# A change to a kernel

A Trainium2 kernel in raw Bass. Each change is traced through the code before it is run; then its result is given, and at the end why.

## The inputs

From the reference program:

~~~python
kernel_name = 'mk_recurrent_d1_jaxref_r8_604d7a'
~~~

The reference program's inputs, by name, type and shape:

~~~text
L0_attn_x: float32 [4, 1024, 128]
L0_attn_ln1_w: float32 [6, 128]
L0_attn_ln1_b: float32 [6, 128]
L0_attn_wq: float32 [6, 128, 128]
L0_attn_wk: float32 [6, 128, 128]
L0_attn_wv: float32 [6, 128, 128]
L0_attn_wo: float32 [6, 128, 128]
L0_attn_bo: float32 [6, 128]
L0_attn_ln2_w: float32 [6, 128]
L0_attn_ln2_b: float32 [6, 128]
L0_attn_w1: float32 [6, 128, 512]
L0_attn_w2: float32 [6, 512, 128]
L0_ffn_router_w: float32 [8, 128]
L0_ffn_router_b: float32 [8]
L0_ffn_expert_w: float32 [8, 128, 128]
L0_ffn_expert_b: float32 [8, 128]
~~~

## The kernel

This version passes the check below. Parts that the changes do not touch are left out, as marked.

~~~python
from contextlib import ExitStack
import concourse.bass as bass
from concourse import mybir
ALU = mybir.AluOpType
ACT = mybir.ActivationFunctionType
AX_X = mybir.AxisListType.X
F32 = mybir.dt.float32
F32R = mybir.dt.float32r
I32 = mybir.dt.int32
U32 = mybir.dt.uint32
BF16 = mybir.dt.bfloat16
EPS = 1e-5
SLOPE = 0.01
def build_program(nc, x_in, ln_params, wq, wk, wv, wo, bo, w1, w2, router_wT, router_b, expert_wT, expert_b, out):
    NBATCH, T, D = x_in.shape
    L = wq.shape[0]
    FF = w1.shape[2]
    E = router_wT.shape[1]
    H = 8
    DH = D // H
    P = 128
    NT = T // P
    HALF = T // 2
    NC = FF // P
    NF = 2 * NC
    assert NBATCH == 4 and D == P and NT == 8 and NC == 4 and E == 8
    with ExitStack() as ctx:
# ... lines 28 to 33 left out
        psT = ps("psT", [P, T])
        psM = ps("psM", [P, T])
        psY = ps("psY", [P, HALF])
        psS = ps("psS", [P, HALF])
        psH = ps("psH", [P, 2, HALF])
        xraw = sb("xraw", [P, NBATCH, T])
        X = sb("X", [P, NBATCH, T])
        gate = sb("gate", [P, NBATCH, T])
        wq_all = sb("wq_all", [P, L, D])
        wk_all = sb("wk_all", [P, L, D])
        wv_all = sb("wv_all", [P, L, D])
        wo_all = sb("wo_all", [P, L, D])
        w1_all = sb("w1_all", [P, L, FF])
        w2_all = sb("w2_all", [P, L, NC, D])
        lnp = sb("lnp", [P, 4, L])
        bo_row = sb("bo_row", [1, L, D])
# ... lines 50 to 67 left out
        xh1 = sb("xh1", [P, 2, T])
        xnT = sb("xnT", [P, T])
# ... lines 70 to 72 left out
        expk = sb("expk", [P, T])
        expkT = sb("expkT", [P, T])
        qmax = sb("qmax", [P, NT * H])
        qsum = sb("qsum", [P, NT * H])
        qrec = sb("qrec", [P, NT * H])
        qe = sb("qe", [P, T])
        qsm = sb("qsm", [P, T])
        qsmT = sb("qsmT", [P, T])
        gT = sb("gT", [P, D])
        ctxT = sb("ctxT", [P, D])
        mix = sb("mix", [P, D])
        bias = sb("bias", [P, L, D])
        xh2 = sb("xh2", [P, T])
        xn2 = sb("xn2", [P, T])
        xn2_hi = sb("xn2_hi", [P, 2, T], F32R)
        xn2_lo = sb("xn2_lo", [P, 2, T], F32R)
        hsl = sb("hsl", [P, 2, HALF])
        hid = sb("hid", [P, NC, HALF])
        Q = 32
        NQ = P // Q
        blocks1 = sb("blocks1", [P, T])
        turned1 = sb("turned1", [P, T])
        turn2 = sb("turn2", [P, 2, T])
# ... lines 96 to 101 stand in the diff
        SLOTS = TT + E
        GROUP = 4
        NGROUP = SLOTS // GROUP
        lg = sb("lg", [P, TT, E])
        lmax = sb("lmax", [P, TT])
        eq = sb("eq", [P, TT, E])
        lmax2 = sb("lmax2", [P, TT])
        le = sb("le", [P, TT, E])
        lsum = sb("lsum", [P, TT])
        top_weight = sb("top_weight", [P, TT])
        onehot = sb("onehot", [P, TT, E], BF16)
        earlier = sb("earlier", [P, P], BF16)
        earlier_f = sb("earlier_f", [P, P])
        every = sb("every", [P, P], BF16)
        ones256 = sb("ones256", [P, TT * E])
        tile_row = sb("tile_row", [P, SLOTS], I32)
        tile_row_f = sb("tile_row_f", [P, SLOTS])
        in_tile = sb("in_tile", [P, E, TT])
        running = sb("running", [P, E, TT])
        count = sb("count", [P, E])
        count_neg = sb("count_neg", [P, E], I32)
        pad_int = sb("pad_int", [P, E], I32)
        pad = sb("pad", [P, E])
# ... lines 125 to 133 left out
        expert_all = turn2[:, :, :].rearrange("p a (e c) -> p (a e) c", c=2 * D)
        zeros = blocks1
        xs_xsT = sb("xs_xsT", [P, 2, GROUP * P])
        xs = xs_xsT[:, 0, :].rearrange("p (g d) -> p g d", d=D)
        xsT = xs_xsT[:, 1, :]
        wb = sb("wb", [P, GROUP, 2 * D])
        ys = sb("ys", [P, GROUP, D])
        bvm = sb("bvm", [P, D])
        sorted_x = nc.dram_tensor("sorted_x", [SLOTS * P, D], F32).ap()
        sorted_y = nc.dram_tensor("sorted_y", [SLOTS * P, D], F32).ap()
        expert_rows = nc.dram_tensor("expert_rows", [E, P, 2 * D], F32).ap()
        WARM_UP = 64
        def expert_tokens(b):
            return (xs_xsT if b % 2 == 0 else wb)[:, :, :].rearrange("p a c -> p (a c)")
        FIRST = 11
        def group_of(s):
            return s - FIRST if 0 <= s - FIRST < NGROUP else None
        S = {}
        def sig(name):
            if name not in S:
                S[name] = sem(name)
            return S[name]
        def wait(eng, name, value):
            if isinstance(value, int) and value <= 0:
# ... lines 158 to 164 stand in the diff
        def pool_subtracts_maxima(n):
            return DIFF_FIRST <= n < DIFF_END
        def by_pool(n):
            return max(0, min(n, STATS_END) - STATS_FIRST)
        def by_vector2(n):
            return n - by_pool(n)
        def by_vector1(n):
            return turned_before1(n) - by_pool(n)
        def turned_before1(n):
# ... lines 174 to 179 stand in the diff
            return n < 2
        def bank_pair(a):
            return a[:, :, :].rearrange("p a t -> p (a t)")
        def attention_bank(n):
            return bank_pair(psH) if in_front(n) else psT[:, :]
        def there(n):
            return 0 <= n < ITEMS
        def parts(n):
            return xn2_hi[:, n % 2, :], xn2_lo[:, n % 2, :]
        def tile(a, t):
            return a[:, t * P:(t + 1) * P]
        def by_head(a):
            return a.rearrange("p (g d) -> p g d", d=DH)
        def over_head(a):
            return a.unsqueeze(2).broadcast_to([P, NT * H, DH])
        def xb(a, b, lo=0, n=T):
            return a[:, b, lo:lo + n]
        def param(k, n):
            return lnp[:, k, n // NBATCH:n // NBATCH + 1]
        def by_block(a):
            return a.rearrange("p (t i d) -> p i t d", i=NQ, d=Q)
        def by_tile(a):
            return a.rearrange("p (j t x) -> p t j x", j=NQ, x=Q)
        def natural(a):
            return a.rearrange("p (t j x) -> p t j x", j=NQ, x=Q)
        block = ctx.enter_context(nc.Block())
        @block.sync
        def _(sp):
            def zero_rows():
                sp.wait_ge(sig("zeros_ready"), 1)
                rows = sorted_x.rearrange("(p r) d -> p (r d)", p=P)
                for k in range(SLOTS // NT):
                    sp.dma_start(rows[:, k * T:(k + 1) * T], zeros[:, :]).then_inc(sig("rows_zeroed"), 16)
            def gather_expert_rows():
                sp.wait_ge(sig("expert_loaded"), 32)
                sp.dma_start(expert_rows.rearrange("e p c -> p e c"), expert_all[:, :, :]) \
                    .then_inc(sig("sorted_rows_out"), 16)
            def rows_of(a, g):
                return a.rearrange("(g s p) d -> p g s d", s=GROUP, p=P)[:, g, :, :]
            def load_group(g):
                sp.dma_start(xs[:, :, :], rows_of(sorted_x, g)).then_inc(sig("sorted_loaded"), 16)
                for k in range(GROUP):
                    e = sp.value_load(tile_expert[0:1, g * GROUP + k:g * GROUP + k + 1], min_val=0, max_val=E - 1)
                    sp.dma_start(wb[:, k, :], expert_rows[bass.ds(e, 1), :, :].rearrange("a p c -> p (a c)")) \
                        .then_inc(sig("sorted_loaded"), 16)
            def groups(s):
                g = group_of(s)
                if g is not None:
                    sp.wait_ge(sig("ys_ready"), g + 1)
                    sp.dma_start(rows_of(sorted_y, g), ys[:, :, :]).then_inc(sig("sorted_rows_out"), 16)
                g = group_of(s + 1)
                if g is not None:
                    if g == 0:
                        sp.wait_ge(sig("sorted_rows_out"), 16)
                        sp.wait_ge(sig("scattered"), 16 * TT)
                        sp.wait_ge(sig("tile_expert_ready"), 1)
                    load_group(g)
            def quadrants(dst, through, name):
# ... lines 238 to 261 stand in the diff
                    sp.dma_start(out[b].rearrange("(p t) d -> p (t d)", p=P), xraw[:, b, :]) \
                        .then_inc(sig("stored"), 16)
                for half in range(2):
                    sp.wait_ge(sig("last_out_ready"), half + 1)
                    cols = slice(half * HALF, (half + 1) * HALF)
                    sp.dma_start(out[NBATCH - 1].rearrange("(p t) d -> p (t d)", p=P)[:, cols],
                                 xraw[:, NBATCH - 1, cols]).then_inc(sig("stored"), 16)
                sp.wait_ge(sig("stored"), 16 * (NBATCH + 1))
            sp.dma_start(xraw[:, 0, :], x_in[0].rearrange("(p t) d -> p (t d)", p=P)) \
                .then_inc(sig("x_first_loaded"), 16)
            sp.dma_start(w1_all[:, 0, :], w1[0]).then_inc(sig("ffn_first_loaded"), 16)
            sp.dma_start(wk_all[:, 0, :], wk[0]).then_inc(sig("first_loaded"), 16)
            sp.dma_start(wq_all[:, 0, :], wq[0]).then_inc(sig("first_loaded"), 16)
            for b in range(1, NBATCH):
                sp.dma_start(xraw[:, b, :], x_in[b].rearrange("(p t) d -> p (t d)", p=P)) \
                    .then_inc(sig(f"x_loaded_{b}"), 16)
                if b == 1:
                    sp.dma_start(wv_all[:, 0, :], wv[0]).then_inc(sig("first_loaded"), 16)
                    sp.dma_start(wo_all[:, 0, :], wo[0]).then_inc(sig("first_loaded"), 16)
            sp.dma_start(w2_all[:, 0, :, :], w2[0].rearrange("(p c) d -> p c d", c=NC)) \
                .then_inc(sig("ffn_first_loaded"), 16)
            for dst, src in ((wk_all, wk), (wq_all, wq), (wv_all, wv), (wo_all, wo)):
                sp.dma_start(dst[:, 1:L, :], src[1:L].rearrange("l p d -> p l d")).then_inc(sig("attn_loaded"), 16)
            sp.dma_start(expert_all[:, :, 0:D], expert_wT).then_inc(sig("expert_loaded"), 16)
            sp.dma_start(expert_all[:, :, D:2 * D],
                         expert_b.rearrange("(a e) d -> a e d", a=1).broadcast_to([P, E, D])) \
                .then_inc(sig("expert_loaded"), 16)
# ... lines 289 to 317 stand in the diff
            def transposes(dst, src):
                for t in range(NT):
                    last = nc.tensor.transpose(tile(dst, t), tile(src, t), ident[:, :])
                return last
            def split_product(dst, hi_w, lo_w, hi_x, lo_x):
                nc.tensor.matmul(dst, hi_w, hi_x, start=True, stop=False)
                nc.tensor.matmul(dst, lo_w, hi_x, start=False, stop=False)
                return nc.tensor.matmul(dst, hi_w, lo_x, start=False, stop=True)
            def first_items_by_feature(b):
                pe.wait_ge(sig("xh1_ready"), xh1_parts(b))
                pe.wait_ge(sig("xh1_half_ready"), b + 1)
                wait(pe, "xnT_ready", b)
                wait(pe, "x1_added", b - 1)
                transposes(bank_pair(psH), xh1[:, b % 2, :]).then_inc(sig("t1_done"), 1)
            def normalised_tiles(b, half):
                pe.wait_ge(sig("x0_ready"), 2 * b + half + 1)
                if half == 0:
                    wait(pe, "lg_ready", b)
                else:
                    pe.wait_ge(sig("xn0T_ready"), 2 * b + 1)
                for t in range(4):
                    last = nc.tensor.transpose(tile(psY, t), xb(gate, b, (4 * half + t) * P, P), ident[:, :])
                last.then_inc(sig("t0_done"), 1)
            def logits(b):
                pe.wait_ge(sig("router_loaded"), 32)
                pe.wait_ge(sig("xn0T_ready"), 2 * b + 2)
                for t in range(NT):
                    last = nc.tensor.matmul(psY[:, t * E:(t + 1) * E], tile(expert_tokens(b), t), rwT[:, :],
                                            start=True, stop=True)
                last.then_inc(sig("logits_done"), 1)
# ... lines 348 to 356 left out
            def turn_rows(g):
                pe.wait_ge(sig("sorted_loaded"), 16 * (GROUP + 1) * (g + 1))
                pe.wait_ge(sig("mix_ready"), FIRST + g - 1)
                for k in range(GROUP):
                    last = nc.tensor.transpose(psS[:, k * P:(k + 1) * P], xs[:, k, :], ident[:, :])
                last.then_inc(sig("xs_turned"), 1)
            def apply_expert(g):
                pe.wait_ge(sig("xsT_ready"), g + 1)
                for k in range(GROUP):
                    last = nc.tensor.matmul(psS[:, k * P:(k + 1) * P], tile(xsT, k), wb[:, k, 0:D], start=True, stop=True)
                last.then_inc(sig("ys_done"), 1)
# ... lines 368 to 371 left out
            def value_bias(l):
# ... lines 373 to 377 left out
                wait(pe, "mix_ready", l)
                nc.tensor.matmul(psS[:, 0:1], wv_all[:, l, :], lnp[:, 1, l:l + 1], start=True, stop=True) \
                    .then_inc(sig("bv_done"), 1)
            def output_bias(l):
                pe.wait_ge(sig("bv_ready"), l + 1)
                nc.tensor.matmul(psS[:, 0:D], bvm[:, :], wo_all[:, l, :], start=True, stop=False)
                nc.tensor.matmul(psS[:, 0:D], eighths[0:1, :], bo_row[:, l, :], start=False, stop=True) \
                    .then_inc(sig("bias_done"), 1)
            def hidden(n, *chunks):
                if not there(n):
                    return
                for i in chunks:
# ... lines 390 to 397 left out
                    wait(pe, "hid_ready", NF * n + i - 1)
# ... lines 399 to 402 left out
            def output(n, *chunks):
                if not there(n):
                    return
                for i in chunks:
# ... lines 407 to 410 left out
                    if c == 0:
                        wait(pe, "y_added", 2 * n + i // NC)
                    for t in range(4):
                        last = nc.tensor.matmul(tile(psY, t), tile(hid[:, c, :], t), w2_all[:, n // NBATCH, c, :],
                                                start=(c == 0 and t == 0), stop=(c == NC - 1), skip_group_check=True)
                    last.then_inc(sig("y_done"), 1)
            def keys(n):
                if there(n):
                    pe.wait_ge(sig("xnT_ready"), n + 1)
                    if n > 0 and in_front(n - 1):
                        pe.wait_ge(sig("expkT_ready"), n)
                    else:
                        wait(pe, "x1_added", n)
                    for h in (0, 1):
                        last = nc.tensor.matmul(psT[:, h * HALF:(h + 1) * HALF], wk_all[:, n // NBATCH, :],
                                                xnT[:, h * HALF:(h + 1) * HALF], start=True, stop=True)
                    last.then_inc(sig("k_done"), 1)
            def queries(n):
                if there(n):
                    pe.wait_ge(sig("xnT_ready"), n + 1)
                    wait(pe, "q_turned", n)
                    if n == 3:
                        pe.wait_ge(sig("place_step"), 2)
                    for h in (0, 1):
                        last = nc.tensor.matmul(psM[:, h * HALF:(h + 1) * HALF], wq_all[:, n // NBATCH, :],
                                                xnT[:, h * HALF:(h + 1) * HALF], start=True, stop=True)
                    last.then_inc(sig("q_done"), 1)
# ... lines 438 to 454 stand in the diff
                if there(n):
                    pe.wait_ge(sig("gT_ready"), n + 1)
                    nc.tensor.matmul(psS[:, 0:D], wv_all[:, n // NBATCH, :], gT[:, :], start=True, stop=True) \
                        .then_inc(sig("ctx_done"), 1)
            def mixing(n):
                if there(n):
                    pe.wait_ge(sig("ctx_ready"), n + 1)
                    nc.tensor.matmul(psS[:, 0:D], ctxT[:, :], wo_all[:, n // NBATCH, :], start=True, stop=True) \
                        .then_inc(sig("mix_done"), 1)
            def attention(n):
# ... lines 465 to 472 stand in the diff
                    last.then_inc(sig("attn_done"), 1)
            def norm2_by_feature(n):
                if n == 0:
                    pe.wait_ge(sig("xh2_ready"), 4)
                    pe.wait_ge(sig("q_turned"), 3)
                else:
                    pe.wait_ge(sig("xh2_ready"), 4 * n + 2)
                    pe.wait_ge(sig("last_xh2_ready"), 1)
                    pe.wait_ge(sig("q_turned"), n + 1)
                transposes(psM, xh2).then_inc(sig("t2_done"), 1)
            warm_up()
            value_bias(0)
            first_items_by_feature(0)
            normalised_tiles(0, 0)
            output_bias(0)
            keys(0)
            queries(0)
            normalised_tiles(0, 1)
            first_items_by_feature(1)
            keys_by_token(0)
            logits(0)
            key_sums(0)
# ... lines 495 to 775 left out
        def _(act):
            def feature_major(b, half):
                act.wait_ge(sig("t0_done"), 2 * b + half + 1)
                wait(act, "logits_done", b - 1)
# ... lines 780 to 784 left out
            def rows_by_feature(g):
                act.wait_ge(sig("xs_turned"), g + 1)
                nc.scalar.activation(xsT[:, :], psS[:, :], ACT.Copy).then_inc(sig("xsT_ready"), 1)
# ... lines 788 to 790 left out
            def slope(n, *chunks):
                if there(n):
                    for i in chunks:
                        act.wait_ge(sig("h_done"), NF * n + i + 1)
                        wait(act, "hid_ready", NF * n + i - 1)
                        nc.scalar.activation(hsl[:, i % 2, :], psH[:, i % 2, :], ACT.Copy, scale=SLOPE) \
                            .then_inc(sig("hsl_ready"), 1)
            def norm1(n, part):
                if there(n):
                    wait(act, "g_done", n - 1)
                    if n < NBATCH:
                        act.wait_ge(sig("both_shift_ready"), n + 1)
                    else:
                        act.wait_ge(sig("ln1_shift"), turned_before1(n) + 1)
                        if n - 2 >= NBATCH:
                            act.wait_ge(sig("blocks1_ready"), turned_before1(n - 2) + 1)
                    for t in (2 * part, 2 * part + 1):
                        if n < NBATCH:
                            src, to, by = xraw, both_shift[:, n, t:t + 1], both_rstd[:, n, t:t + 1]
                        else:
                            src, to, by = X, shift[:, 0, t:t + 1], rstd[:, 0, t:t + 1]
                        last = nc.scalar.activation(tile(xh1[:, n % 2, :], t), xb(src, n % NBATCH, t * P, P),
                                                    ACT.Identity, bias=to, scale=by)
                    last.then_inc(sig("xh1_ready"), 1)
            def norm2(n, part):
                if there(n):
# ... lines 817 to 819 left out
                    wait(act, "blocks2_ready", turned_before2(n))
                    for t in (2 * part, 2 * part + 1):
                        last = nc.scalar.activation(tile(xh2, t), xb(X, n % NBATCH, t * P, P), ACT.Identity,
                                                    bias=shift[:, 1, t:t + 1], scale=rstd[:, 1, t:t + 1])
                    last.then_inc(sig("xh2_ready"), 1)
            def attention_input(n):
                if there(n):
                    wait(act, "k_done", n)
                    wait(act, "q_done", n)
                    if n < NBATCH:
                        act.wait_ge(sig("t1_done"), n + 1)
                        act.wait_ge(sig("param_loaded"), 16 * 2)
                        nc.scalar.activation(xnT[:, :], bank_pair(psH), ACT.Identity, bias=param(1, n),
                                             scale=param(0, n)).then_inc(sig("xnT_ready"), 1)
                    else:
                        act.wait_ge(sig("turned1_ready"), 16 * NQ * (turned_before1(n) + 1))
                        nc.scalar.activation(natural(xnT[:, :]), by_tile(turned1[:, :]), ACT.Identity,
                                             bias=param(1, n), scale=param(0, n)).then_inc(sig("xnT_ready"), 1)
            def hidden_input(n):
                if not there(n):
                    return
                wait(act, "xn2_lo_ready", 2 * n)
                if n == 0 or n == ITEMS - 1:
                    act.wait_ge(sig("t2_done"), 1 if n == 0 else 2)
                    nc.scalar.activation(xn2[:, :], psM[:, :], ACT.Identity, bias=param(3, n), scale=param(2, n)) \
                        .then_inc(sig("xn2_ready"), 1)
                else:
                    act.wait_ge(sig("turned2_ready"), 16 * NQ * (turned_before2(n) + 1))
                    nc.scalar.activation(natural(xn2[:, :]), by_tile(turned2), ACT.Identity, bias=param(3, n),
                                         scale=param(2, n)).then_inc(sig("xn2_ready"), 1)
                act.wait_ge(sig("xn2_ready"), n + 1)
                wait(act, "h_done", NF * (n - 1))
                nc.scalar.activation(parts(n)[0], xn2[:, :], ACT.Copy).then_inc(sig("xn2_hi_ready"), 1)
# ... lines 853 to 864 stand in the diff
                if there(n):
                    act.wait_ge(sig("qe_ready"), n + 1)
                    nc.scalar.activation(qe[:, :], qe[:, :], ACT.Exp).then_inc(sig("expq_ready"), 1)
            act.dma_start(rwT[:, :], router_wT).then_inc(sig("router_loaded"), 16)
            act.dma_start(lnp[:, :, :], ln_params).then_inc(sig("param_loaded"), 16)
            act.dma_start(bo_row[:, :, :], bo.rearrange("l (a d) -> a l d", a=1)).then_inc(sig("param_loaded"), 16)
            norm1(0, 0)
            norm1(0, 1)
            attention_input(0)
            act.dma_start(rb_bc[:, :], router_b.rearrange("(a e) -> a e", a=1).broadcast_to([P, E])) \
                .then_inc(sig("router_loaded"), 16)
            norm1(1, 0)
            norm1(1, 1)
            feature_major(0, 0)
            exp_keys(0)
            feature_major(0, 1)
            attention_input(1)
            keys_by_token(0)
            exp_queries(0)
            feature_major(1, 0)
            exp_keys(1)
            norm1(2, 0)
            feature_major(1, 1)
# ... lines 888 to 1042 left out
            def slot(s):
# ... lines 1044 to 1054 left out
                if s != ITEMS + 1:
                    norm2(s - 2, 2)
                exp_keys(s - 1)
                if s != ITEMS + 1:
# ... lines 1059 to 1115 left out
        def _(dve):
            def tile_statistics(norm, name, src, tiles=range(NT)):
                for t in tiles:
                    last = nc.vector.bn_stats(st[:, norm, t, :], src(t))
                last.then_inc(sig(name + "_st"), 1)
            def token_statistics(norm, name, st_count, count):
# ... lines 1122 to 1129 left out
                nc.vector.tensor_scalar(sdev[:, norm, :], sdev[:, norm, :], 1.0 / D, EPS, ALU.mult, ALU.add) \
# ... lines 1131 to 1134 left out
            def input_statistics(b):
# ... lines 1136 to 1140 left out
                for t in range(NT):
                    last = nc.vector.bn_stats(st[:, k, t, :], xb(xraw, b, t * P, P))
                last.then_inc(sig("in_st"), 1)
# ... lines 1144 to 1151 left out
                nc.vector.tensor_scalar(sdev[:, k, :], sdev[:, k, :], 1.0 / D, None, ALU.mult) \
# ... lines 1153 to 1159 left out
            def first_norm1_half(b):
                dve.wait_ge(sig("both_shift_ready"), b + 1)
                wait(dve, "g_done", b - 1)
                for t in range(NT // 2, NT):
                    last = nc.vector.tensor_scalar(tile(xh1[:, b % 2, :], t), xb(xraw, b, t * P, P),
                                                   both_rstd[:, b, t:t + 1], both_shift[:, b, t:t + 1],
                                                   ALU.mult, ALU.add)
                last.then_inc(sig("xh1_half_ready"), 1)
            def last_norm2_half():
                n = ITEMS - 1
                dve.wait_ge(sig("ln2_shift"), n + 1)
                dve.wait_ge(sig("blocks2_ready"), turned_before2(n))
                for t in range(NT // 2, NT):
                    last = nc.vector.tensor_scalar(tile(xh2, t), xb(X, n % NBATCH, t * P, P), rstd[:, 1, t:t + 1],
                                                   shift[:, 1, t:t + 1], ALU.mult, ALU.add)
                last.then_inc(sig("last_xh2_ready"), 1)
# ... lines 1176 to 1276 left out
            def expert_bias(g):
                dve.wait_ge(sig("ys_done"), g + 1)
                dve.wait_ge(sig("sorted_rows_out"), 16 * (g + 1))
                nc.vector.tensor_tensor(ys[:, :, :], psS[:, :].rearrange("p (k d) -> p k d", d=D), wb[:, :, D:2 * D],
# ... lines 1281 to 1283 left out
            def stage_w1(l):
                wait(dve, "h_done", NF * 4 * l)
# ... lines 1286 to 1291 left out
            def add_y(n, half):
                if there(n) and n < ITEMS - 1:
# ... lines 1294 to 1301 left out
            def gate_last():
# ... lines 1303 to 1305 left out
                dve.wait_ge(sig("xh2_ready"), 4 * (ITEMS - 1) + 2)
                nc.vector.tensor_tensor(X[:, b, :], gate[:, b, :], X[:, b, :], ALU.mult).then_inc(sig("gated"), 1)
            def last_output(half):
# ... lines 1309 to 1311 left out
                dve.wait_ge(sig("y_done"), NF * (ITEMS - 1) + NC * (half + 1))
                nc.vector.tensor_tensor(gate[:, b, cols], gate[:, b, cols], psY[:, :], ALU.mult) \
                    .then_inc(sig("y_added"), 1)
                dve.wait_ge(sig("y_added"), 2 * (ITEMS - 1) + half + 1)
                dve.wait_ge(sig("input_gated"), 1)
                nc.vector.tensor_tensor(xraw[:, b, cols], xraw[:, b, cols], gate[:, b, cols], ALU.add) \
                    .then_inc(sig("last_out_ready"), 1)
            def leaky(n, *chunks):
                if there(n):
                    for i in chunks:
                        dve.wait_ge(sig("hsl_ready"), NF * n + i + 1)
                        wait(dve, "y_done", NF * n + i - 3)
                        nc.vector.tensor_tensor(hid[:, i % NC, :], psH[:, i % 2, :], hsl[:, i % 2, :], ALU.max) \
                            .then_inc(sig("hid_ready"), 1)
            def add_attention(n):
                if there(n):
                    dve.wait_ge(sig("attn_done"), n + 1)
                    if n < NBATCH:
                        dve.wait_ge(sig("x0_ready"), 2 * n + 2)
# ... lines 1331 to 1333 left out
            def statistics2(n):
                if there(n):
                    dve.wait_ge(sig("x1_added"), n + 1)
                    wait(dve, "ln2_shift", n)
# ... lines 1338 to 1340 left out
            def statistics1(n, half):
                if there(n) and n >= NBATCH:
                    wait(dve, "y_added", 2 * (n - NBATCH) + half + 1)
                    wait(dve, "ln1_shift", turned_before1(n))
                    norm1_half(n % NBATCH, half)
            def variances1(n):
                if there(n) and n >= NBATCH:
                    k = turned_before1(n)
                    wait(dve, "ln1_shift", k)
                    if not pool_makes_statistics(n):
                        token_statistics(0, "ln1", 2 * k + 2, by_vector1(n) + 1)
            def blocks_of_norm1(n):
                if there(n) and n >= NBATCH:
                    k = turned_before1(n)
                    dve.wait_ge(sig("xh1_ready"), xh1_parts(n))
                    wait(dve, "through1_ready", 16 * k)
                    if k == 0:
                        dve.wait_ge(sig("rows_zeroed"), 16 * (SLOTS // NT))
                    nc.vector.transpose(blocks1[:, :], by_block(xh1[:, n % 2, :])).then_inc(sig("blocks1_ready"), 1)
            def blocks_of_norm2(n):
                if there(n) and 0 < n < ITEMS - 1:
                    k = turned_before2(n)
                    dve.wait_ge(sig("xh2_ready"), 4 * (n + 1))
                    wait(dve, "through2_ready", 16 * k)
# ... lines 1365 to 1370 stand in the diff
                    nc.vector.tensor_reduce(negkmax[:, n % 2:n % 2 + 1], psT[:, :], AX_X, ALU.max, negate=True) \
                        .then_inc(sig("negkmax_ready"), 1)
            def query_blocks(n):
                if there(n):
                    dve.wait_ge(sig("q_done"), n + 1)
                    wait(dve, "qsm_ready", n)
                    nc.vector.transpose(qe[:, :], psM[:, :]).then_inc(sig("q_turned"), 1)
            def query_maxima(n):
                if there(n):
                    dve.wait_ge(sig("q_turned"), n + 1)
                    wait(dve, "qe_ready", n)
                    nc.vector.tensor_reduce(qmax[:, :], by_head(qe[:, :]), AX_X, ALU.max) \
                        .then_inc(sig("qmax_ready"), 1)
            def query_differences(n):
                if there(n) and not pool_subtracts_maxima(n):
                    dve.wait_ge(sig("qmax_ready"), n + 1)
                    nc.vector.tensor_tensor(by_head(qe[:, :]), by_head(qe[:, :]), over_head(qmax[:, :]),
                                            ALU.subtract).then_inc(sig("qe_ready"), 1)
            def queries_by_feature(n):
                if there(n):
                    dve.wait_ge(sig("qsm_ready"), n + 1)
                    wait(dve, "attn_done", n)
                    nc.vector.transpose(qsmT[:, :], qsm[:, :]).then_inc(sig("qsmT_ready"), 1)
# ... lines 1394 to 1398 left out
            def sum_reciprocals(n):
                if there(n):
                    dve.wait_ge(sig("qsum_ready"), n + 1)
                    nc.vector.reciprocal(qrec[:, :], qsum[:, :]).then_inc(sig("qrec_ready"), 1)
                    dve.wait_ge(sig("expk_ready"), n + 1)
                    nc.vector.reciprocal(krec[:, :], ksum[:, n % 2:n % 2 + 1]).then_inc(sig("krec_ready"), 1)
            def scale_key_sums(n):
                if there(n):
                    dve.wait_ge(sig("g_done"), n + 1)
                    nc.vector.tensor_scalar(gT[:, :], psS[:, 0:D], param(0, n), None, ALU.mult) \
                        .then_inc(sig("gT_ready"), 1)
            def mask_context(n):
                if there(n):
# ... lines 1412 to 1414 left out
                    nc.vector.tensor_tensor(ctxT[:, :], psS[:, 0:D], head_mask[:, :], ALU.mult) \
                        .then_inc(sig("ctx_ready"), 1)
            def finish_mix(n):
                if there(n):
# ... lines 1419 to 1422 left out
                    wait(dve, "attn_done", n)
                    nc.vector.scalar_tensor_tensor(mix[:, :], psS[:, 0:D], krec[:, 0:1], bias[:, n // NBATCH, :],
# ... lines 1425 to 1428 left out
            def value_bias(l):
# ... lines 1430 to 1432 left out
                nc.vector.tensor_scalar(bvm[:, :], eighths[:, :], psS[:, 0:1], None, ALU.mult) \
                    .then_inc(sig("bv_ready"), 1)
            def output_bias(l):
                dve.wait_ge(sig("bias_done"), l + 1)
                nc.vector.tensor_copy(bias[:, l, :], psS[:, 0:D]).then_inc(sig("bias_ready"), 1)
# ... lines 1438 to 1672 left out
            mask_context(8)
            finish_mix(8)
            blocks_of_norm1(9)
            leaky(6, 4)
            leaky(6, 5)
            def slot(s):
                add_y(s - 4, 0)
                statistics1(s, 0)
                if s % NBATCH == 3 and s < ITEMS:
                    stage_w1(s // NBATCH)
                leaky(s - 4, 6)
                leaky(s - 4, 7)
                queries_by_feature(s - 2)
                add_attention(s - 2)
                statistics2(s - 2)
                add_y(s - 4, 1)
                statistics1(s, 1)
                if group_of(s) is not None:
                    expert_bias(group_of(s))
                leaky(s - 3, 0)
                variances1(s)
                key_maxima(s - 1)
                leaky(s - 3, 1)
# ... lines 1696 to 1701 stand in the diff
                query_sums(s - 1)
                scale_key_sums(s - 1)
                sum_reciprocals(s - 1)
                mask_context(s - 1)
                blocks_of_norm1(s)
                leaky(s - 3, 4)
                leaky(s - 3, 5)
                finish_mix(s - 1)
            for s in range(10, 24):
                slot(s)
            add_y(20, 0)
            leaky(20, 6)
            leaky(20, 7)
            queries_by_feature(22)
            add_attention(22)
            statistics2(22)
            leaky(21, 0)
            add_y(20, 1)
            gated(0)
            leaky(21, 1)
            leaky(21, 2)
            query_blocks(23)
            query_maxima(23)
# ... lines 1725 to 1767 left out
        def _(pool):
# ... lines 1769 to 1800 left out
            def small_statistics(norm, name, st_count, count):
# ... lines 1802 to 1809 left out
                nc.gpsimd.tensor_scalar(sdev[:, norm, :], sdev[:, norm, :], 4.0 / D, 4.0 * EPS, ALU.mult, ALU.add) \
# ... lines 1811 to 1845 left out
            def normalise_input(b, half):
                pool.wait_ge(sig("in_shift"), b + 1)
                for t in range(half * NT // 2, (half + 1) * NT // 2):
                    last = nc.gpsimd.tensor_scalar(xb(gate, b, t * P, P), xb(xraw, b, t * P, P),
                                                   rstd[:, 2 + b, t:t + 1], shift[:, 2 + b, t:t + 1],
                                                   ALU.mult, ALU.add)
                last.then_inc(sig("x0_ready"), 1)
            def scatter(tiles):
                pool.wait_ge(sig("row_ready"), 1)
                pool.wait_ge(sig("x0_ready"), 2 * NBATCH)
# ... lines 1856 to 1866 left out
            def weigh(b):
                pool.wait_ge(sig(f"gathered_{b}"), 16 * NT)
                pool.wait_ge(sig("top_weight_ready"), 1)
                by_tile = gate[:, b, :].rearrange("p (t d) -> p t d", d=D)
                nc.gpsimd.tensor_tensor(by_tile, by_tile,
                                        top_weight[:, b * NT:(b + 1) * NT].unsqueeze(2).broadcast_to([P, NT, D]),
# ... lines 1873 to 1884 left out
            def deviations2(n):
                if there(n):
                    wait(pool, "xh2_ready", 4 * n)
# ... lines 1888 to 1892 left out
            def deviations1(n):
                if there(n) and n >= NBATCH:
                    k = turned_before1(n)
                    if k > 0:
                        pool.wait_ge(sig("xh1_ready"), xh1_parts(n - 1))
                    if pool_makes_statistics(n):
                        small_statistics(0, "ln1", 2 * k + 2, by_pool(n) + 1)
                        reciprocal_half_deviations(0, "ln1", by_pool(n) + 1, k + 1)
                    else:
                        reciprocal_deviations(0, "ln1", by_vector1(n) + 1, k + 1)
            def query_differences(n):
                if there(n) and pool_subtracts_maxima(n):
                    pool.wait_ge(sig("qmax_ready"), n + 1)
                    nc.gpsimd.tensor_tensor(by_head(qe[:, :]), by_head(qe[:, :]), over_head(qmax[:, :]),
                                            ALU.subtract).then_inc(sig("qe_ready"), 1)
            def scale_queries(n):
                if there(n):
                    pool.wait_ge(sig("qrec_ready"), n + 1)
                    wait(pool, "qsmT_ready", n)
                    nc.gpsimd.tensor_tensor(by_head(qsm[:, :]), by_head(qe[:, :]), over_head(qrec[:, :]), ALU.mult) \
                        .then_inc(sig("qsm_ready"), 1)
            def move_rows(s, quarter):
                if 6 <= s < 10:
                    scatter(range(8 * (s - 6) + 2 * quarter, 8 * (s - 6) + 2 * quarter + 2))
                if 21 <= s < 25:
                    gather(range(8 * (s - 21) + 2 * quarter, 8 * (s - 21) + 2 * quarter + 2))
            def add_last_input():
                pool.wait_ge(sig("gated"), 3)
                nc.gpsimd.tensor_tensor(xraw[:, NBATCH - 1, :], xraw[:, NBATCH - 1, :], X[:, NBATCH - 1, :], ALU.add) \
# ... lines 1922 to 1927 stand in the diff
            identity()
            heads()
            half_negative()
            first_deviations(0)
            input_deviations(0)
            normalise_input(0, 0)
            first_deviations(1)
            normalise_input(0, 1)
            no_rows()
            input_deviations(1)
            normalise_input(1, 0)
            normalise_input(1, 1)
            input_deviations(2)
            query_differences(0)
            scale_queries(0)
            rows_of_tiles()
            first_deviations(2)
            normalise_input(2, 0)
            normalise_input(2, 1)
            first_deviations(3)
            deviations2(0)
            query_differences(1)
            scale_queries(1)
# ... lines 1951 to 2013 left out
            def slot(s):
                move_rows(s, 0)
                move_rows(s, 1)
                if s % NBATCH == 3 and s < ITEMS:
# ... lines 2018 to 2026 left out
                if s == ITEMS - 1:
# ... lines 2028 to 2052 left out
def kernel(**inputs):
# ... lines 2054 to 2058 left out
    laid_out = {
        "x": a["attn_x"],
        "ln_params": _np.stack([a[f"attn_{k}"].T for k in ("ln1_w", "ln1_b", "ln2_w", "ln2_b")], axis=1),
        "wq": a["attn_wq"], "wk": a["attn_wk"], "wv": a["attn_wv"], "wo": a["attn_wo"], "bo": a["attn_bo"],
        "w1": a["attn_w1"], "w2": a["attn_w2"],
        "router_wT": a["ffn_router_w"].T, "router_b": a["ffn_router_b"],
# ... lines 2065 to 2068 left out
    for name, value in laid_out.items():
        value = _np.ascontiguousarray(value)
        arrays[f"in_{name}_dram"] = value
        args.append(nc.dram_tensor(f"in_{name}_dram", value.shape, _mybir.dt.from_np(value.dtype),
                                   kind="ExternalInput").ap())
    for i, (shape, dtype) in enumerate(_OUTS):
        dt = _mybir.dt.from_np(_np.dtype(dtype))
        args.append(nc.dram_tensor(f"out_{i}_dram", shape, dt, kind="ExternalOutput").ap())
# ... lines 2077 to 2079 left out
~~~

## The check

Each version is built for the chip and then run in the instruction-level simulator with its race detector on. The run must end, and the outputs must be finite and agree with the reference within bounds. A version can fail by a data race, a semaphore race, a deadlock, NaN or inf, wrong values, a read of memory that it has not written, or a refusal by the build. The simulator fills memory that was never written with NaN and refuses most reads of bytes that still belong to an earlier tile. The race detector takes semaphore waits and drains, with what follows from them, as order. Queue order serves between TensorE's matmuls and transposes, except in the row-tile case below; on another engine it does not order a compute instruction's write after an earlier compute instruction's read, whatever the distance. It also counts as data races, when nothing orders them, two engines on one PSUM bank and 32-partition quadrant, reads included; two matmuls from different row tiles of one tiling mode into one bank and quadrant; and two Pool instructions in which different Q7 cores both read or both write the same 16 partitions, the cores being counted from each operand's start partition. A wait on an engine's compute instruction covers its earlier compute instructions. Most reads of SBUF or PSUM bytes last written under another tensor's name are refused, padding included.

## Change 1, to the kernel above

~~~diff
--- before.py
+++ after.py
@@ -96,6 +96,8 @@
         blocks2, turned2 = turn2[:, 0, :], turn2[:, 1, :]
         through1 = nc.dram_tensor("through1", [P, T], F32).ap()
         through2 = nc.dram_tensor("through2", [P, T], F32).ap()
+        blocksk = xraw[:, 0, :]
+        throughk = nc.dram_tensor("throughk", [P, T], F32).ap()
         rwT = sb("rwT", [P, E])
         rb_bc = sb("rb_bc", [P, E])
         TT = NBATCH * NT
@@ -158,7 +160,7 @@
                 return
             eng.wait_ge(sig(name), value)
         ITEMS = NBATCH * L
-        STATS_FIRST, STATS_END = 10, 19
+        STATS_FIRST, STATS_END = 10, 20
         DIFF_FIRST, DIFF_END = 10, 20
         def pool_makes_statistics(n):
             return STATS_FIRST <= n < STATS_END
@@ -174,6 +176,13 @@
             return max(0, min(n, ITEMS) - NBATCH)
         def turned_before2(n):
             return max(0, min(n, ITEMS - 1) - 1)
+        TURNED_FIRST, TURNED_END = 10,20
+        def attention_turned(n):
+            return TURNED_FIRST <= n < TURNED_END
+        def turned_before_a(n):
+            return max(0, min(n, TURNED_END) - TURNED_FIRST)
+        def by_tensor_before(n):
+            return n - turned_before_a(n)
         def xh1_parts(n):
             return 2 * min(n + 1, NBATCH) + 4 * max(0, n + 1 - NBATCH)
         def in_front(n):
@@ -238,24 +247,46 @@
                 for i in range(NQ):
                     sp.dma_start(dst[i * Q:(i + 1) * Q, :].rearrange("d (j x) -> d j x", j=NQ),
                                  through.rearrange("(j d) (i x) -> i d j x", j=NQ, i=NQ)[i]).then_inc(sig(name), 16)
-            def feature_major1(n):
+            def store_blocks1(n):
                 if there(n) and n >= NBATCH:
                     k = turned_before1(n)
                     sp.wait_ge(sig("blocks1_ready"), k + 1)
                     wait(sp, "turned1_ready", 16 * NQ * k)
                     sp.dma_start(through1, blocks1[:, :]).then_inc(sig("through1_ready"), 16)
+            def load_turned1(n):
+                if there(n) and n >= NBATCH:
+                    k = turned_before1(n)
                     sp.wait_ge(sig("through1_ready"), 16 * (k + 1))
                     wait(sp, "xnT_ready", n)
                     quadrants(turned1, through1, "turned1_ready")
-            def feature_major2(n):
+            def store_blocks2(n):
                 if there(n) and 0 < n < ITEMS - 1:
                     k = turned_before2(n)
                     sp.wait_ge(sig("blocks2_ready"), k + 1)
                     wait(sp, "turned2_ready", 16 * NQ * k)
                     sp.dma_start(through2, blocks2).then_inc(sig("through2_ready"), 16)
+            def load_turned2(n):
+                if there(n) and 0 < n < ITEMS - 1:
+                    k = turned_before2(n)
                     sp.wait_ge(sig("through2_ready"), 16 * (k + 1))
                     wait(sp, "xn2_ready", n)
                     quadrants(turned2, through2, "turned2_ready")
+            def store_blocksk(n):
+                if attention_turned(n):
+                    k = turned_before_a(n)
+                    sp.wait_ge(sig("blocksk_ready"), k + 1)
+                    wait(sp, "turnedk_ready", 16 * NQ * k)
+                    sp.dma_start(throughk, blocksk).then_inc(sig("throughk_ready"), 16)
+            def load_turnedk(n):
+                if attention_turned(n):
+                    k = turned_before_a(n)
+                    sp.wait_ge(sig("throughk_ready"), 16 * (k + 1))
+                    wait(sp, "g_done", n)
+                    quadrants(expkT, throughk, "turnedk_ready")
+            def load_input_again(b):
+                wait(sp, "throughk_ready", 16 * turned_before_a(ITEMS))
+                sp.dma_start(xraw[:, b, :], x_in[b].rearrange("(p t) d -> p (t d)", p=P)) \
+                    .then_inc(sig("input_again"), 16)
             def store_output():
                 for b in range(NBATCH - 1):
                     sp.wait_ge(sig("out_ready"), b + 1)
@@ -289,29 +320,48 @@
             zero_rows()
             sp.dma_start(w1_all[:, 1:L, :], w1[1:L].rearrange("l p f -> p l f")).then_inc(sig("ffn_loaded"), 16)
             gather_expert_rows()
-            feature_major2(1)
-            feature_major2(2)
-            feature_major1(4)
-            feature_major2(3)
-            feature_major1(5)
+            store_blocks2(1)
+            load_turned2(1)
+            store_blocks2(2)
+            load_turned2(2)
+            store_blocks1(4)
+            load_turned1(4)
+            store_blocks2(3)
+            load_turned2(3)
+            store_blocks1(5)
+            load_turned1(5)
             for l in range(1, L):
                 sp.dma_start(w2_all[:, l, :, :], w2[l].rearrange("(p c) d -> p c d", c=NC)) \
                     .then_inc(sig("ffn_loaded"), 16)
-            feature_major1(6)
-            feature_major2(4)
-            feature_major2(5)
-            feature_major1(7)
-            feature_major1(8)
-            feature_major2(6)
-            feature_major2(7)
-            feature_major1(9)
+            store_blocks1(6)
+            load_turned1(6)
+            store_blocks2(4)
+            load_turned2(4)
+            store_blocks2(5)
+            load_turned2(5)
+            store_blocks1(7)
+            load_turned1(7)
+            store_blocks1(8)
+            load_turned1(8)
+            store_blocks2(6)
+            load_turned2(6)
+            store_blocks2(7)
+            load_turned2(7)
+            store_blocks1(9)
+            load_turned1(9)
             def slot(s):
                 groups(s)
-                feature_major2(s - 2)
-                feature_major1(s)
+                store_blocks2(s - 2)
+                load_turned2(s - 2)
+                store_blocks1(s)
+                load_turned1(s)
+                store_blocksk(s - 1)
+                load_turnedk(s - 1)
             for s in range(10, 24):
                 slot(s)
-            feature_major2(22)
+            load_input_again(0)
+            store_blocks2(22)
+            load_turned2(22)
             store_output()
         @block.tensor
         def _(pe):
@@ -438,17 +488,22 @@
             def keys_by_token(n):
                 if there(n):
                     pe.wait_ge(sig("expk_ready"), n + 1)
-                    transposes(psT, expk).then_inc(sig("tk_done"), 1)
+                    if not attention_turned(n):
+                        transposes(psT, expk).then_inc(sig("tk_done"), 1)
             def key_sums(n):
                 if there(n):
-                    pe.wait_ge(sig("expkT_ready"), n + 1)
+                    if attention_turned(n):
+                        pe.wait_ge(sig("turnedk_ready"), 16 * NQ * (turned_before_a(n) + 1))
+                    else:
+                        pe.wait_ge(sig("expkT_ready"), by_tensor_before(n) + 1)
                     wait(pe, "mix_ready", n)
                     if n < L:
                         pe.wait_ge(sig("bias_ready"), n + 1)
                     if group_of(n + 1) is not None:
                         pe.wait_ge(sig("ys_ready"), group_of(n + 1) + 1)
                     for t in range(NT):
-                        last = nc.tensor.matmul(psS[:, 0:D], tile(xh1[:, n % 2, :], t), tile(expkT, t),
+                        e = by_tile(expkT[:, :])[:, t] if attention_turned(n) else tile(expkT, t)
+                        last = nc.tensor.matmul(psS[:, 0:D], tile(xh1[:, n % 2, :], t), e,
                                                 start=(t == 0), stop=(t == NT - 1))
                     last.then_inc(sig("g_done"), 1)
             def context(n):
@@ -465,8 +520,10 @@
                 if there(n):
                     pe.wait_ge(sig("mix_ready"), n + 1)
                     pe.wait_ge(sig("qsmT_ready"), n + 1)
-                    if not in_front(n):
-                        pe.wait_ge(sig("expkT_ready"), n + 1)
+                    if attention_turned(n):
+                        pe.wait_ge(sig("expk_ready"), n + 1)
+                    elif not in_front(n):
+                        pe.wait_ge(sig("expkT_ready"), by_tensor_before(n) + 1)
                     for t in range(NT):
                         last = nc.tensor.matmul(tile(attention_bank(n), t), tile(qsmT, t), mix[:, :],
                                                 start=True, stop=True)
@@ -853,12 +910,13 @@
             def exp_keys(n):
                 if there(n):
                     act.wait_ge(sig("negkmax_ready"), n + 1)
-                    wait(act, "tk_done", n)
+                    wait(act, "tk_done", by_tensor_before(n))
+                    wait(act, "blocksk_ready", turned_before_a(n))
                     nc.scalar.activation(expk[:, :], psT[:, :], ACT.Exp, bias=negkmax[:, n % 2:n % 2 + 1],
                                          accum_out=ksum[:, n % 2:n % 2 + 1]).then_inc(sig("expk_ready"), 1)
             def keys_by_token(n):
-                if there(n):
-                    act.wait_ge(sig("tk_done"), n + 1)
+                if there(n) and not attention_turned(n):
+                    act.wait_ge(sig("tk_done"), by_tensor_before(n) + 1)
                     wait(act, "g_done", n)
                     nc.scalar.activation(expkT[:, :], psT[:, :], ACT.Copy).then_inc(sig("expkT_ready"), 1)
             def exp_queries(n):
@@ -1365,6 +1423,16 @@
                     if k == 0:
                         dve.wait_ge(sig("sorted_rows_out"), 16)
                     nc.vector.transpose(blocks2, by_block(xh2[:, :])).then_inc(sig("blocks2_ready"), 1)
+            def blocks_of_keys(n):
+                if attention_turned(n):
+                    k = turned_before_a(n)
+                    dve.wait_ge(sig("expk_ready"), n + 1)
+                    if k == 0:
+                        dve.wait_ge(sig("x0_ready"), 2)
+                        dve.wait_ge(sig("xh1_ready"), xh1_parts(0))
+                    else:
+                        dve.wait_ge(sig("throughk_ready"), 16 * k)
+                    nc.vector.transpose(blocksk, by_block(expk[:, :])).then_inc(sig("blocksk_ready"), 1)
             def key_maxima(n):
                 if there(n):
                     dve.wait_ge(sig("k_done"), n + 1)
@@ -1696,6 +1764,7 @@
                 query_blocks(s - 1)
                 query_maxima(s - 1)
                 query_differences(s - 1)
+                blocks_of_keys(s - 1)
                 blocks_of_norm2(s - 2)
                 leaky(s - 3, 2)
                 leaky(s - 3, 3)
@@ -1922,6 +1991,8 @@
                     .then_inc(sig("input_gated"), 1)
             def add_input(b, count):
                 pool.wait_ge(sig("gated"), count)
+                if b == 0:
+                    pool.wait_ge(sig("input_again"), 16)
                 nc.gpsimd.tensor_tensor(xraw[:, b, :], xraw[:, b, :], gate[:, b, :], ALU.add) \
                     .then_inc(sig("out_ready"), 1)
             ranks()
~~~

### Trace

1. Hunks in the diff's order.
- Hunk 1: `blocksk = xraw[:, 0, :]` and DRAM `throughk`.
- Hunk 2: `STATS_END` 19 to 20.
- Hunk 3: `TURNED_FIRST, TURNED_END = 10,20`, with `attention_turned`, `turned_before_a`, `by_tensor_before`.
- Hunk 4 (SP): `feature_major1/2` each split into a store and a load; new `store_blocksk`, `load_turnedk` and `load_input_again`, with semaphores `throughk_ready`, `turnedk_ready`, `input_again`.
- Hunk 5 (SP order): the prologue is unrolled; `slot(s)` gains `store_blocksk(s - 1)` and `load_turnedk(s - 1)` at its end; `load_input_again(0)` follows slot 23.
- Hunks 6 and 7 (PE): `keys_by_token` only waits for turned items; `key_sums` waits on `turnedk_ready` and reads `by_tile(expkT)[:, t]`; `attention` changes its wait on psT.
- Hunk 8 (ACT): `exp_keys` waits on `tk_done` and `blocksk_ready`; `keys_by_token` skips turned items.
- Hunks 9 and 10 (DVE): `blocks_of_keys(s - 1)` placed after `query_differences(s - 1)`.
- Hunk 11 (Pool): `add_input` with b = 0 waits on `input_again`.

2. Layout of the turned keys. Does the DRAM route yield the transposed tile? `by_block` orders expk's columns as (i, t, d) with i=4, t=8, d=32. The 32x32 block transpose puts expk[32j+x, 128t+32i+d] at partition 32j+d, column (i, t, x). `quadrants` sends i to the partition quadrant and j to the outer column: expkT[32i+d, (j, t, x)]. `by_tile(...)[:, t]` then gives partition = token 32i+d, and columns (j, x) = feature 32j+x. That is the transposed tile, 4 x 32 = 128 elements against `psS[:, 0:D]`. The values are right. The operand stays in SBUF with partitions in dim 0.

3. Counts. For n=10, `turned_before_a` = 0 and `by_tensor_before` = 10. For n=15 they are 5 and 10; for n=20, 10 and 10; for n=23, 10 and 13. `exp_keys(10)` waits `tk_done` >= 10, which covers the transposes of items 0..9. `exp_keys(20)` waits `blocksk_ready` >= 10, all ten block transposes. `keys_by_token(20)` on ACT waits `tk_done` >= 11, the increment of PE's item 20. `key_sums(20)` waits `expkT_ready` >= 11. Each `quadrants` adds 4 x 16 = 64 = `16 * NQ`. The counts agree.

4. Reuse of expkT and psT. `load_turnedk(10)` waits `g_done` >= 10, so `key_sums(9)` has read expkT. At n=20 ACT waits `g_done` >= 20, and `key_sums(19)` had itself waited for the full `turnedk_ready`, so the DMA writes had landed. `attention(n)` writes psT after `expk_ready` >= n+1; that exp followed `negkmax_ready`, so both readers of psT are finished. `keys(n+1)` waits `x1_added` >= n+1. No race here.

5. Reuse of xraw batch 0. Who still reads it when `blocks_of_keys(10)` writes? Pool's `normalise_input(0, ...)` is closed by `x0_ready` >= 2. ACT's `norm1(0, ...)` is closed by `xh1_ready` >= `xh1_parts(0)` = 2. DVE's own `first_norm1_half(0)` read raises `xh1_half_ready`, which PE waits for before `t1_done`; ACT waits for that before `xnT_ready`, and PE before `k_done`, on which `key_maxima(0)` waits. The later reader `add_input(0, ...)` waits `input_again`, whose DMA is issued after `throughk_ready` >= 160. The bytes are the original input again.

6. `STATS_END`. At n=19 DVE's `variances1` now skips `token_statistics`, and Pool's `deviations1(19)` takes `small_statistics` with count `by_pool(19)+1` = 10. At n=20 `by_pool` = 10 and `by_vector1(20)` = 16-10 = 6, so DVE's count resumes at 7. The formulas are closed over the constants; the bodies in the left-out lines cannot be followed.

7. Queue order, first turned item. Does every instruction between producer and consumer of turned item 10 get to run? The item belongs to slot 11, since each engine's slot uses s-1. SP, slot 11, in order: `groups(11)`, `store_blocks2(9)`, `load_turned2(9)`, `store_blocks1(11)`, `load_turned1(11)`, `store_blocksk(10)`, `load_turnedk(10)`.
- `store_blocks1(11)` has k = `turned_before1(11)` = 7 and does `sp.wait_ge(sig("blocks1_ready"), k + 1)`, so it needs 8.
- The eighth increment is DVE's `blocks_of_norm1(11)`; items 4..10 give seven.

8. DVE, slot 11, in printed order: `blocks_of_keys(10)`, `blocks_of_norm2(9)`, leaky, `query_sums(10)`, `scale_key_sums(10)`, `sum_reciprocals(10)`, `mask_context(10)`, `blocks_of_norm1(11)`.
- `scale_key_sums(10)` does `dve.wait_ge(sig("g_done"), n + 1)`, needing 11.
- `blocks_of_norm1(11)` is behind that wait. Could it be issued earlier elsewhere? The DVE prologue's last `blocks_of_norm1` call is `blocks_of_norm1(9)`, and slot 10 issues `blocks_of_norm1(10)`. An extra earlier call would sit before slot 10 and would make the `blocks1_ready` sequence disagree with k, so slot 11's call is the eighth.

9. PE: the eleventh `g_done` comes from `key_sums(10)`, which first does `pe.wait_ge(sig("turnedk_ready"), 16 * NQ * (turned_before_a(n) + 1))`, needing 64. The only source of `turnedk_ready` is `load_turnedk(10)` on SP, behind `store_blocks1(11)`.

10. The ring is therefore: SP `store_blocks1(11)` waits for DVE `blocks_of_norm1(11)`; DVE is held at `scale_key_sums(10)` for `g_done` 11; PE is held in `key_sums(10)` for `turnedk_ready` 64; the DMA that raises it stands behind SP's first wait. By the Trainium skill's DMA page, a semaphore wait is taken on the issuing sequencer before dispatch, so SP cannot pass over to the later DMAs. Was the ring open before? Formerly `key_sums(10)` waited on `expkT_ready`, raised by ACT from PE's transposes with no SP part, so `g_done` did not depend on SP's place in the slot.

11. Remaining places. SP's prologue keeps the old pairs in the old order, so splitting them changes nothing there. `load_input_again(0)` waits 160 of `throughk_ready`, never reached once slot 11 stalls. DVE's `blocks_of_keys(10)` does run, but its ordering is closed in step 5, so it gives no earlier race.

12. Weighing. Data layout, counts and buffer reuse hold on the printed lines. The wait cycle of step 10 is certain on every schedule, because each link is a semaphore with one producer in a fixed queue place, and it is met at the first turned item. The forecast is a deadlock in slot 11.

Verdict before the run: it deadlocks (chance of passing: 3 in 100).

### Result

The version deadlocked.

~~~text
DeadlockException: Deadlock detected!
simulate(): machine quiescent with 9 timeline(s) still parked — deadlock:
  Core 0: PE waits for SP, SP waits for DVE, DVE waits for PE.
  Core 0: PE is stuck at I-2483 (EventSemaphore, just before kernel.py:506): turnedk_ready (Sem127) is 0 and must be >= 64. SP I-356 (DMACopy, kernel.py:248) would add 16, but comes 9 instructions after I-344, where SP is stuck; 39 more instructions would add to it.
  Core 0: SP is stuck at I-344 (EventSemaphore, just before kernel.py:255): blocks1_ready (Sem116) is 7 and must be >= 8. DVE I-7301 (StreamTranspose, kernel.py:1417) would add 1, but comes 5 instructions after I-7292, where DVE is stuck; 12 more instructions would add to it.
  Core 0: DVE is stuck at I-7292 (TensorScalarPtr, kernel.py:1476): g_done (Sem126) is 10 and must be >= 11. PE I-2491 (Matmult, kernel.py:506) would add 1, but comes 8 instructions after I-2483, where PE is stuck; 13 more instructions would add to it.
  Core 0: PL is stuck at I-9074 (EventSemaphore, just before kernel.py:1981): qrec_ready (Sem197) is 10 and must be >= 11. DVE I-7294 (Reciprocal, kernel.py:1470) would add 1, but comes 1 instruction after I-7292, where DVE is stuck; 13 more instructions would add to it.
  Core 0: ACT is stuck at I-5040 (EventSemaphore, just before kernel.py:853): h_done (Sem165) is 68 and must be >= 6
~~~

## Trying a fix

Step 10 found this ring: PE wants `turnedk_ready` 64 (at 0), SP wants `blocks1_ready` 8 (at 7), DVE wants `g_done` 11 (at 10). SP must issue the key store and loads before `store_blocks1(s)`, preferably also before `store_blocks2(s - 2)`, matching DVE's order.

~~~diff
--- before.py
+++ after.py
@@ -352,10 +352,10 @@
             def slot(s):
                 groups(s)
+                store_blocksk(s - 1)
+                load_turnedk(s - 1)
                 store_blocks2(s - 2)
                 load_turned2(s - 2)
                 store_blocks1(s)
                 load_turned1(s)
-                store_blocksk(s - 1)
-                load_turnedk(s - 1)
             for s in range(10, 24):
                 slot(s)
~~~

`blocks_of_keys(s - 1)` precedes `blocks_of_norm2(s - 2)` and `scale_key_sums(s - 1)` on DVE, so SP's key waits now need neither `g_done` of the same item nor a later DVE write. No count or buffer changes. The remaining risk is a fault that the deadlock hid: the unprinted statistics bodies with `STATS_END` 20, or a race that the skipped ACT waits on `g_done` used to close. Passing is likely. Chance of passing: 80 in 100.

The patched version passed the check.

The run confirms that the ring is gone and that the hidden faults which the forecast feared did not show; the patched version was not run on a chip. The patch cures the fault. Placing the key calls ahead of `store_blocks2(s - 2)` as well is a choice: the ring needed only a place ahead of `store_blocks1(s)`. It gives up issuing item s - 2's store and loads before SP's wait on `throughk_ready`.

## Why change 1 failed

The deciding rule is in the code, each engine's program order. The Trainium skill's DMA page adds that waits are taken on the issuing sequencer before dispatch, and its hang page lists unsatisfiable waits as a cause. A chip would hang too (not run).

The trace in hindsight. The forecast before the run was right. Steps 7 to 10 decided it, and the counts they give stand in the message.

Step 6 left the statistics bodies open, in left-out lines; the patched version keeps `STATS_END` at 20 and passes, so in the simulator that part holds. The same pass supports steps 2 to 5 on layout, counts and reuse of `expkT`, `psT` and `xraw`, though it settles nothing about a chip. The trace named no second fault, and the pass shows none.

To carry over. When a result that one engine's queue needs is rerouted through DMAs on another queue, place those DMAs before any wait in that queue whose producer cannot run until the consumer of the result has run, whether through a semaphore or through its own place in a queue. Trace the first rerouted item through every engine's slot order.
